# A change to a kernel

A Trainium2 kernel in Tile. Each change is traced through the code before it is run; then its result is given, and at the end why.

## The inputs

From the reference program:

~~~python
kernel_name = 'mk_xattn_ffn_d4_seqx_r4_9437e5'
~~~

The reference program's inputs, by name, type and shape:

~~~text
x: float32 [16, 256, 256]
ctx_1024: float32 [16, 256, 256]
mask_BxS2_ik0: int32 [16, 256]
L0_xattn_Wq: float32 [256, 256]
L0_xattn_Wk: float32 [256, 256]
L0_xattn_Wv: float32 [256, 256]
L0_ffn_Wg: float32 [8, 256]
L0_ffn_ln_scale: float32 [8, 256]
L0_ffn_ln_bias: float32 [8, 256]
L0_ffn_W1: float32 [8, 256, 64]
L0_ffn_b1: float32 [8, 64]
L0_ffn_W2: float32 [8, 64, 256]
L0_ffn_b2: float32 [8, 256]
L1_xattn_w_q: float32 [256, 256]
L1_xattn_w_kv: float32 [256, 512]
L1_xattn_w_proj: float32 [256, 256]
L1_xattn_b_proj: float32 [256]
L1_xattn_g_x: float32 [256]
L1_xattn_b_x: float32 [256]
L1_xattn_g_kv: float32 [256]
L1_xattn_b_kv: float32 [256]
L1_ffn_Wg: float32 [256, 16]
L1_ffn_W1: float32 [16, 256, 1024]
L1_ffn_A1: float32 [16, 256, 16]
L1_ffn_B1: float32 [16, 16, 1024]
L1_ffn_W2: float32 [16, 1024, 256]
L1_ffn_A2: float32 [16, 1024, 16]
L1_ffn_B2: float32 [16, 16, 256]
L2_xattn_Wq: float32 [256, 256]
L2_xattn_bq: float32 [256]
L2_xattn_Wk: float32 [256, 256]
L2_xattn_bk: float32 [256]
L2_xattn_Wv: float32 [256, 256]
L2_xattn_bv: float32 [256]
L2_xattn_Wo: float32 [256, 256]
L2_xattn_bo: float32 [256]
L2_ffn_ln1_w: float32 [256]
L2_ffn_c_attn_w: float32 [256, 768]
L2_ffn_c_proj_w: float32 [256, 256]
L2_ffn_ln2_w: float32 [256]
L2_ffn_router_w: float32 [256, 8]
L2_ffn_w1: float32 [256, 4096]
L2_ffn_w2: float32 [4096, 256]
L3_xattn_g1: float32 [256]
L3_xattn_b1: float32 [256]
L3_xattn_g2: float32 [256]
L3_xattn_b2: float32 [256]
L3_xattn_Wq: float32 [256, 512]
L3_xattn_Wkv: float32 [256, 1024]
L3_xattn_Wout: float32 [512, 256]
L3_xattn_bout: float32 [256]
L3_ffn_weight: float32 [256, 256]
L3_ffn_bias: float32 [256]
~~~

## The kernel

This version passes the check below. Parts that the changes do not touch are left out, as marked.

~~~python
from contextlib import ExitStack, contextmanager
import ml_dtypes
import numpy as np
import concourse.bass as bass
import concourse.tile as tile
from concourse import bass_isa, mybir
F32 = mybir.dt.float32
BF16 = mybir.dt.bfloat16
BF = ml_dtypes.bfloat16
I32 = mybir.dt.int32
U32 = mybir.dt.uint32
AF = mybir.ActivationFunctionType
# ... lines 13 to 16 left out
P = 128
B = 16
S = 256
D = 256
NI = S // P
NC = D // P
# ... lines 23 to 36 left out
class Stack:
# ... lines 38 to 48 left out
    def side(self, n=10**6, keep=0):
        for _ in range(min(n, len(self.sides) - keep)):
            self.sides.pop(0)()
    def side_sums(self):
        if self.ps_side is not None:
            return self.tile(self.ps_side, [P, 2, S], "side")
        pool, tag = self.ps_spare
        return self.tile(pool, [P, 2, NI, S], tag)[:, 0]
    def name(self, what):
        self.uid += 1
        return f"{what}_{self.uid}"
    @contextmanager
    def psum(self, big, out, one):
        with ExitStack() as ctx:
            pool = lambda name, bufs: ctx.enter_context(
                self.tc.tile_pool(name=self.name(name), bufs=bufs, space=bass.MemoryType.PSUM)
# ... lines 65 to 67 left out
    def tile(self, pool, shape, tag, dtype=F32):
        return pool.tile(shape, dtype, tag=tag, name=self.name(tag))
# ... lines 70 to 98 left out
    def loaded(self, key, shape, dtype=F32):
        t = self.tile(self.keep, shape, key, dtype)
        self.nc.scalar.dma_start(t, self.a[key])
        return t
    def load_rows(self, first, behind):
        nc = self.nc
        for b in range(first, behind):
            t = self.tile(self.keep, [P, NI, D], f"x{b}")
            nc.sync.dma_start(t, self.a["x"][b].rearrange("(i p) d -> p i d", p=P))
            self.x.append(t)
    def context(self, pool, b):
        t = self.tile(pool, [P, NI, D], "ctx")
        self.nc.sync.dma_start(t, self.a["ctx_1024"][b].rearrange("(i p) d -> p i d", p=P))
        return t
    def column(self, pool, key, n):
        t = self.tile(pool, [P, n], key)
        self.nc.sync.dma_start(t, self.a[key])
        return t
    def row(self, pool, key, n=D):
        t = self.tile(pool, [1, n], key)
        self.nc.sync.dma_start(t, self.a[key])
        return t
    def row_all(self, pool, key, n=D):
        t = self.tile(pool, [P, n], key)
        self.nc.sync.dma_start(t, self.a[key].partition_broadcast(P))
        return t
    def matrix(self, pool, src, tag, n):
        t = self.tile(pool, [P, src.shape[0] // P, n], tag)
        self.nc.sync.dma_start(t, src.rearrange("(c p) n -> p c n", p=P))
        return t
    def mean_var(self, pool, src, tag):
# ... lines 130 to 132 left out
        for i in range(NI):
            nc.vector.bn_stats(st[:, i, :], src[:, i, :])
# ... lines 135 to 147 left out
    def centred(self, pool, src, mv, r, tag):
        t = self.tile(pool, [P, NI, D], tag)
        self.centre(t, src, mv, r)
        return t
    def centre(self, into, src, mv, r):
        for i in range(NI):
            self.nc.vector.tensor_scalar(
                into[:, i, :], src[:, i, :], mv[:, i, 0:1], r[:, i : i + 1], ALU.subtract, ALU.mult
            )
    def transposed(self, src, dst, scale=None, shift=None, ps=None):
# ... lines 158 to 160 left out
        for c in range(NC):
            for i in range(NI):
                nc.tensor.transpose(
                    ps[:, c, i * P : (i + 1) * P], src[:, i, c * P : (c + 1) * P], self.ident
# ... lines 165 to 215 left out
    def attention16(self, plan, *, after=None, **how):
# ... lines 217 to 219 left out
        with ExitStack() as ctx:
            pool = lambda name, bufs: ctx.enter_context(
                tc.tile_pool(name=self.name(name), bufs=bufs, reuse_waits="tile")
            )
            self.att1, self.att, self.att3 = pool("a1", 1), pool("a2", 2), pool("a3", 3)
# ... lines 225 to 229 left out
            with tc.manual_schedule(engines=ALL):
# ... lines 231 to 239 left out
                at = lambda b: work[b] if 0 <= b < B else None
                lags = [lag for step in plan for _, lag in step]
                for it in range(-max(lags), B - min(lags)):
                    if self.ready and self.ready.asked <= it + 4 < B:
                        self.fetches += self.ready.fetched(it + 4)
                    for s in range(8):
                        self.scores(at(it), at(it + 1), s)
# ... lines 247 to 251 left out
                        for piece, lag in plan[s]:
                            if piece == "chores":
                                for _ in range(min(3, len(self.chores)) if it >= 0 else 0):
                                    self.chores.pop(0)()
                            elif at(it + lag):
                                getattr(self, "do_" + piece.rstrip("0123"))(at(it + lag), *map(int, piece[len(piece.rstrip("0123")):]))
                        if at(it + 1) or at(it - 2):
# ... lines 259 to 284 left out
    def do_results(self, w):
        if self.ready:
            if "results" not in w:
                w["results"] = self.ready.combine(w["b"])
            for _ in range(3):
# ... lines 290 to 308 left out
    def do_q(self, w, t=None):
# ... lines 310 to 315 left out
        ps = self.half(w, "psq", how["wq"], w["xT"], t)
# ... lines 317 to 329 left out
    def do_k(self, w, t):
        nc, how = self.nc, self.how
        ps = self.half(w, "psk", how["wk"], w["cT"], t)
# ... lines 333 to 339 left out
    def half(self, w, key, m, src, t):
        if t == 0:
            w[key] = self.tile(self.ps_1, [P, 2, S], "ps1")
        for c in range(NC):
            self.nc.tensor.matmul(
                w[key][:, t, :], m[:, c, t * P : (t + 1) * P], src[:, c, :], start=c == 0, stop=c == NC - 1
            )
        return w[key]
    def half_of_rows(self, w, key, src, m, i):
        if i == 0:
            w[key] = self.tile(self.ps_1, [P, NI, D], "ps1")
        for c in range(NC):
            self.nc.tensor.matmul(
                w[key][:, i, :], src[:, c, i * P : (i + 1) * P], m[:, c, :], start=c == 0, stop=c == NC - 1
            )
        return w[key]
    def do_v(self, w, i):
        nc, how = self.nc, self.how
        ps = self.half_of_rows(w, "psv", w["cT"], how["wv"], i)
# ... lines 359 to 362 left out
        into, part = v[:, :, :, 0:16], heads(ps)
        if how.get("relu"):
            nc.scalar.activation(into, part, AF.Relu)
        else:
            nc.scalar.copy(into, part)
    def scores(self, we, wm, s):
        nc, causal, masked, scale = self.nc, self.is_causal, self.masked, self.how["scale"]
        t, e, jj = s // 4, s // 2 % 2, s % 2
        rows = lambda j: slice(32 * j, 32 * j + (32 if e else 16))
        group = lambda j: slice(32 * j, 32 * j + 32)
# ... lines 373 to 376 left out
        for i in range(NI):
            at = slice(i * P, (i + 1) * P)
            for u in range(2):
                if we:
# ... lines 381 to 383 left out
                    nc.tensor.matmul(
                        pe[:, u, i, lo:S], k[rows(j), t, at], q[rows(j), t, lo:S], start=True, stop=False
                    )
                if wm:
# ... lines 388 to 390 left out
                    nc.tensor.matmul(
                        pm[:, u, i, 0:hi], q[rows(j), t, at], k[rows(j), t, 0:hi], start=True,
                        stop=not (causal or masked),
                    )
                if we:
                    j = 2 * jj + u
                    sel = self.sel[:, e, :] if not masked else we["fill"][:, e, at]
# ... lines 398 to 406 left out
            if wm and causal:
                for g in range(4):
                    for u in range(2):
                        rows_of = group(2 * (1 - jj) + u)
                        nc.tensor.matmul(
                            pm[:, u, i, at], self.parts[rows_of, g], self.causal[rows_of, g], start=False, stop=g == 3
# ... lines 413 to 428 left out
        if wm:
            into = wm["max"][:, t, :, 2 * (1 - jj) : 2 * (1 - jj) + 2, e, 0].rearrange("p i u -> p u i")
            if causal:
                for i in range(NI):
                    nc.vector.tensor_reduce(
                        into[:, :, i], pm[:, :, i, 0 : (i + 1) * P], AX.X, ALU.max, negate=True
                    )
            else:
                nc.vector.tensor_reduce(into, pm, AX.X, ALU.max, negate=True)
# ... lines 438 to 448 left out
        ps = self.tile(self.ps_1, [P, S], "ps1", BF16)
# ... lines 450 to 472 left out
    def do_quotients(self, w, t):
        nc = self.nc
        if t == 0:
            w["o"] = self.tile(self.att1, [P, NI, D], "o")
        ps = self.tile(self.ps_1, [P, NI, 2, P], "ps1")
# ... lines 478 to 480 left out
        ps = ps.rearrange("p i e (j r) -> p i (e j) r", r=32)
# ... lines 482 to 500 left out
        ps = self.half_of_rows(w, "pso", w["oT"], self.how["wo"], i)
# ... lines 502 to 504 left out
    def weights16(self, name, out=True):
        keys = ("wq", "wk", "wv") + (("wo",) if out else ())
        return {k: self.matrix(self.aw, self.a[name + k], k, D) for k in keys}
# ... lines 508 to 517 left out
    def attention64(self, *, after, **how):
        nc, tc = self.nc, self.tc
        self.how, self.after = how, after
        plan = [[(p[:-2], int(p[-2:])) for p in step.split()] for step in self.PLAN64]
        with ExitStack() as ctx:
            pool = lambda name, bufs, **kw: ctx.enter_context(
                tc.tile_pool(name=self.name(name), bufs=bufs, reuse_waits="tile", **kw)
            )
            space = dict(space=bass.MemoryType.PSUM)
            self.att1, self.att, self.pTs = pool("a1", 1), pool("a2", 2), pool("a4", 4)
            self.ps_m, self.ps_t, self.ps_1 = pool("ps_m", 2, **space), pool("ps_t", 1, **space), pool("ps_1", 3, **space)
            with tc.manual_schedule(engines=ALL):
                work = [{"b": b, "P": {}, "PT": {}, "oT": None} for b in range(B)]
                at = lambda b: work[b] if 0 <= b < B else None
                self.ps_spare, self.v_free = (self.ps_m, "psm"), (2,)
                self.ready.standing(self.att1)
                for it in range(-3, B + 3):
                    if self.ready.asked <= it + 3 < B:
                        self.fetches += self.ready.fetched(it + 3)
                    for s in range(8):
                        self.side(2 if it < 0 else 10**6)
                        for piece, lag in plan[s]:
                            name = piece.rstrip("0123")
                            if piece == "chores":
                                for _ in range(min(3, len(self.chores))):
# ... lines 543 to 546 left out
                            elif at(it + lag):
                                getattr(self, name + "64")(at(it + lag), *map(int, piece[len(name) :]))
# ... lines 549 to 564 left out
    def results64(self, w):
        if "results" not in w:
            w["results"] = self.ready.combine(w["b"])
        for _ in range(2):
# ... lines 569 to 579 left out
    def half64(self, m, src, t):
        ps = self.tile(self.ps_1, [P, 2, S], "ps1")
        for u in range(2):
            for c in range(NC):
                self.nc.tensor.matmul(
                    ps[:, u, :], m[:, c, (2 * t + u) * P : (2 * t + u + 1) * P], src[:, c, :],
# ... lines 586 to 593 left out
    def scores64(self, w, t):
        q, k = w["q"], w["k"]
        pm = w["pm", t] = self.tile(self.ps_m, [P, 2, NI, S], "psm")
        for i in range(NI):
            for u in range(2):
                rows = slice(HD * u, HD * u + HD)
# ... lines 600 to 605 left out
        p, pm = self.tile(self.pTs, [P, 2, NI, S], "P"), w.pop(("pm", t))
# ... lines 607 to 623 left out
        ps = self.tile(self.ps_t, [P, NI, S], "pst")
# ... lines 625 to 641 left out
    def p64(self, w, i):
        nc, xs, wo = self.nc, self.x[w["b"]][:, i, :], self.how["wo"]
        ps = self.tile(self.ps_1, [P, D], "ps1")
# ... lines 645 to 647 left out
    def weights64(self, pool):
        return {k: self.tile(pool, [P, 4 if k == "wo" else NC, D if k == "wo" else HN * HD], k) for k in ("wq", "wk", "wv", "wo")}
# ... lines 650 to 653 left out
    def layer0(self):
        nc, tc, a = self.nc, self.tc, self.a
        with ExitStack() as ctx:
            own = ctx.enter_context(tc.tile_pool(name="l0", bufs=1))
            w = self.weights16("L0_", out=False)
            r = Routed(self, own, e=8, k=1, run=8, hidden=64, gate="L0_wg", tag="L0")
            t = {}
            def weights(one):
                t["w1"] = self.tile(one, [P, NC, 8, 64], "w1")
                for c in range(NC):
                    nc.sync.dma_start(t["w1"][:, c], a["L0_w1"][:, c * P : (c + 1) * P, :].rearrange("e p h -> p e h"))
                for key in ("ls", "lb"):
                    t[key] = self.tile(one, [P, NC, 8], key)
                    nc.sync.dma_start(t[key], a["L0_" + key].rearrange("(c p) e -> p c e", p=P))
                t["b1"] = self.tile(one, [64, 8], "b1")
                nc.sync.dma_start(t["b1"], a["L0_b1"])
                nc.sync.dma_start(r.w2[0:64], a["L0_w2"].rearrange("e h d -> h e d"))
                nc.sync.dma_start(r.w2[64:65], a["L0_b2"])
            def scaled(one):
                both = self.tile(one, [P, 8, NC * 64 + 1], "w1b")
                nc.vector.memset(both, 0.0)
                for c in range(NC):
                    nc.vector.tensor_tensor(
                        both[:, :, c * 64 : (c + 1) * 64], t["w1"][:, c], bcast(t["ls"][:, c], 2, 64), ALU.mult
                    )
                ps = self.tile(self.ps_1, [64, 8], "ps1")
                for e in range(8):
                    for c in range(NC):
                        nc.tensor.matmul(
                            ps[:, e : e + 1], t["w1"][:, c, e, :], t["lb"][:, c, e : e + 1],
                            start=c == 0, stop=c == NC - 1,
                        )
                nc.vector.tensor_tensor(both[0:64, :, NC * 64], ps, t["b1"], ALU.add)
                nc.sync.dma_start(r.w1.rearrange("(e p) n -> p e n", p=P), both)
            def after(b, rows):
                mv = self.mean_var(self.att, rows, "i")
                rs = self.rstd(self.att, mv, "i", True)
                yield
                xn = self.centred(self.att, rows, mv, rs, "rn")
                yield
                yield from r.route(self.att, b, xn)
            self.begin1()
            with tc.tile_pool(name="l0w", bufs=1) as one:
                load = lambda first: lambda: self.load_rows(first, min(first + 4, B))
                clear, *zeros = r.clear(one)
                self.chores += [load(4), r.constants, clear, r.begin, lambda: weights(one), load(8)]
                self.chores += [load(12), self.load1, *zeros]
                for n, fill in enumerate(self.ahead1.fills()):
                    self.chores.insert(8 + 2 * n, fill)
                self.chores.insert(10, lambda: scaled(one))
                self.attention16("L0", relu=True, scale=0.25, after=after, later=self.ahead1, rows=lambda: self.load_rows(1, 4), **w)
            self.next_weights = {k: self.matrix(self.aw, a["L1_" + k], k, D) for k in ("wq", "wo")}
            with self.low_rank1():
                r.experts(AF.Gelu, head=(14, 10), each=1, keep=10, sides=True)
    def begin1(self):
        self.held1 = ExitStack()
        self.right = lambda name, bufs, held=self.held1: held.enter_context(
            self.tc.tile_pool(name=name, bufs=bufs, side="right")
        )
        one, a = self.right("l1a", 1), self.a
        w = {k: self.tile(one, [P, NC, D], k) for k in ("wk", "wv")}
        scale, shift = self.tile(one, [P, 2], "gkv"), self.tile(one, [P, 2], "bkv")
        def load1():
            for k in ("wk", "wv"):
                self.nc.sync.dma_start(w[k], a["L1_" + k].rearrange("(c p) n -> p c n", p=P))
            self.nc.sync.dma_start(scale, a["L1_gkv"])
            self.nc.sync.dma_start(shift, a["L1_bkv"])
        self.load1 = load1
        self.ahead1 = Ahead(self, self.right, "L1", **w, norm=True, scale=scale, shift=shift, masked=True)
    @contextmanager
    def low_rank1(self):
        nc, a = self.nc, self.a
        own = self.right("l1", 1)
        r = self.routed1 = Routed(self, own, e=16, k=4, run=4, hidden=1024, gate="L1_wg", tag="L1")
        with ExitStack() as held:
            lora = self.right("lora", 3, held)
            def load(e):
                def go():
                    nc.sync.dma_start(r.w2[:, e], a["L1_w2"][e].rearrange("(f p) d -> p f d", p=P))
                return go
            def low_rank(e, half):
# ... lines 735 to 765 stand in the diff
            pieces.insert(6, r.begin)
            sums = [low_rank(e, half) for e in range(4) for half in range(2)]
            self.sides += [sums[0][0], sums[1][0]]
            for n, (_, first, second) in enumerate(sums):
                if n % 2 == 0:
                    self.sides.append(load(n // 2))
                self.sides += [*pieces[:2], *(read for read, *_ in sums[n + 2 : n + 3]), first, second]
                del pieces[:2]
            self.sides += pieces
            yield
    def layer1(self):
        r, w = self.routed1, self.next_weights
        with self.held1:
            self.held2 = ExitStack()
            pool = lambda name, bufs: self.held2.enter_context(self.tc.tile_pool(name=name, bufs=bufs))
            one = pool("l2x", 1)
            kv = {k: self.matrix(self.aw, self.a["L2_" + k], k, D) for k in ("wk", "wv")}
            self.ahead2 = Ahead(
                self, pool, "L2", **kv, k_add=self.column(one, "L2_bk", 2), v_add=self.row_all(one, "L2_bv")
            )
            with self.tc.tile_pool(name="l1x", bufs=1) as own:
                col = lambda key: self.column(own, key, 2)
                def after(b, rows):
                    mv = self.mean_var(self.att, rows, "i")
                    rs = self.rstd(self.att, mv, "i")
                    yield
                    xn = self.centred(self.att, rows, mv, rs, "rn")
                    yield
                    yield from r.route(self.att, b, xn)
                self.attention16(
                    "L1", scale=0.25, q_twice=True, q_scale=col("L1_gx"), q_shift=col("L1_bx"), masked=True,
                    o_add=self.row_all(own, "L1_bo"), after=after, ahead=self.ahead1, later=self.ahead2, **w,
                )
            w = self.next_weights = {k: self.matrix(self.aw, self.a["L2_" + k], k, D) for k in ("wq", "wo")}
            r.experts(AF.Gelu_apprx_tanh, head=(8, 4), sides=True)
    def layer2_attention(self):
        w = self.next_weights
        with self.held2, self.tc.tile_pool(name="l2a", bufs=1) as own:
            self.attention16(
                "L2", scale=0.25, q_add=self.column(own, "L2_bq", 2), o_add=self.row_all(own, "L2_bo"),
                ahead=self.ahead2, banks=(3, 1, 1), **w,
            )
    def layer2_ffn(self, loads, w3):
        nc, tc, a = self.nc, self.tc, self.a
        with ExitStack() as ctx:
            own = ctx.enter_context(tc.tile_pool(name="l2", bufs=1))
            w = self.weights16("L2f_")
            ln1 = self.column(own, "L2f_ln1", 2)
            r = Routed(
                self, own, e=8, k=2, run=8, hidden=512, gate="L2f_wg", tag="L2", scale=self.column(own, "L2f_ln2", 2),
                w1=a["L2f_w1"],
            )
            def load(e):
                def go():
                    at = slice(e * 512, e * 512 + 512)
                    nc.sync.dma_start(r.w2[:, e], a["L2f_w2"][at, :].rearrange("(f p) d -> p f d", p=P))
                return go
            self.chores += [r.constants, *(load(e) for e in range(3)), r.begin, *(load(e) for e in range(3, 8)), *loads]
            def after(b, rows):
                mv = self.mean_var(self.att, rows, "i")
                rs = self.rstd(self.att, mv, "i")
                yield
                xn = self.centred(self.att, rows, mv, rs, "rn")
                nc.gpsimd.tensor_tensor(self.x[b], self.x[b], rows, ALU.add)
                yield
                yield from r.route(self.att, b, xn)
            self.held3 = ExitStack()
            pool = lambda name, bufs: self.held3.enter_context(self.tc.tile_pool(name=name, bufs=bufs, side="right"))
            one = pool("l3x", 1)
            col = lambda key: self.column(one, key, 2)
            self.ahead3 = Ahead(
                self, pool, "L3", wk=w3["wk"], wv=w3["wv"], norm=True, scale=col("L3_g2"), shift=col("L3_b2"),
            )
            self.attention16(
                "L2f", own=True, causal=True, scale=0.25, q_twice=True, q_scale=ln1, inner=True, after=after,
                later=self.ahead3, **w
            )
            r.experts(AF.Gelu, head=(12, 7), each=1, keep=24, sides=True)
    def layer3_attention(self, w):
        nc, a = self.nc, self.a
        with self.held3, self.tc.tile_pool(name="l3", bufs=1) as own:
            col = lambda key: self.column(own, key, 2)
# ... lines 848 to 864 left out
    def fp8_scale(self, pool, sums, amax, tag):
        nc = self.nc
        row = self.tile(sums, [P, 2, S], "ps1")[0:1, 0, 0:P]
# ... lines 868 to 875 left out
    def fp8_rounded(self, pool, src, s, s20, dst, n):
        nc = self.nc
        t, big = self.tile(pool, [P, NC, n], "t8"), self.tile(pool, [P, NC, n], "big8")
        nc.scalar.activation(big, src, AF.Copy, scale=s20)
        nc.scalar.activation(t, src, AF.Copy, scale=s)
# ... lines 881 to 885 left out
    def layer3(self, out, w):
        nc, tc = self.nc, self.tc
        with ExitStack() as ctx:
# ... lines 889 to 891 left out
            wt, bias = self.tile(one, [P, NC, D], "w"), self.tile(one, [3, D], "bias")
# ... lines 893 to 895 left out
            wq = self.tile(one, [P, NC, D], "wq8", BF16)
            def scaled(sums, values, tag):
                n = values.shape[-1]
                ps = self.tile(sums, [P, 2, S], "ps1")[:, 0, 0:n]
# ... lines 900 to 906 left out
            def rounded():
# ... lines 908 to 914 left out
                self.fp8_rounded(one, wt, both[:, 0:1], both[:, 1:2], wq, D)
# ... lines 916 to 920 left out
            sums, ps_1 = (ctx.enter_context(tc.tile_pool(name=n, bufs=b, **space)) for n, b in (("pss", 2), ("psq", 4)))
            with tc.manual_schedule(engines=ALL):
                x_max = self.tile(one, [P, 1], "x_max")
                nc.vector.tensor_reduce(x_max, self.x_maxes, AX.X, ALU.max)
                s, inv = self.fp8_scale(one, sums, x_max, "x")
# ... lines 926 to 930 left out
                three = scaled(sums, three, "x")
                nc.vector.tensor_scalar(bias, bias, three[0:3, 0:1], ws[0:3, 0:1], ALU.mult, ALU.mult)
                bias3 = self.tile(one, [3, D], "bias3", BF16)
                for n in range(3):
                    part = self.tile(one, [3, D], f"part{n}", BF16)
# ... lines 936 to 938 left out
                    at = self.ident[0:3, n : n + 1]
                    if n == 0:
                        nc.vector.tensor_scalar(bias3, part, at, None, ALU.mult)
                    else:
                        nc.vector.scalar_tensor_tensor(bias3, part, at, bias3, ALU.mult, ALU.add)
# ... lines 944 to 948 left out
                for b in range(B):
                    ps = self.tile(ps_1, [P, NI, D], "psq")
# ... lines 951 to 958 left out
                    o = self.tile(two, [P, NI, D], "o16", BF16)
# ... lines 960 to 962 left out
    def run(self, out):
        self.load_rows(0, 1)
        self.constants()
        self.sent = self.tile(self.dram, [8 * Routed.region, D], "sent")
        self.results = self.tile(self.dram, [Routed.most * P, D], "results")
# ... lines 968 to 970 left out
        with self.tc.tile_pool(name="l3w", bufs=1) as pool:
# ... lines 972 to 974 left out
class Ahead:
    def __init__(self, stack, pool, name, *, wk, wv, norm=False, scale=None, shift=None, k_add=None, v_add=None, masked=False):
        s = self.s = stack
        self.one, self.two, self.four = (pool(what, n) for what, n in (("ahead1", 1), ("ahead2", 2), ("ahead4", 4 if norm else 3)))
# ... lines 979 to 1041 left out
    def turn(self, w):
        w["cT"] = self.s.tile(self.two, [P, NC, S], "cT")
        self.s.transposed(w["ctx"], w["cT"], self.scale, self.shift, self.s.side_sums())
    def keys(self, w, h):
# ... lines 1046 to 1049 left out
        ps = s.side_sums()
# ... lines 1051 to 1065 left out
    def values(self, w):
        s, nc = self.s, self.s.nc
        ps = s.side_sums()
# ... lines 1069 to 1075 left out
        into, part = v[:, :, :, 0:16], heads(ps)
        if self.v_add is not None:
            nc.vector.tensor_tensor(into, part, heads(bcast(self.v_add, 1, NI)), ALU.add)
        else:
            nc.scalar.copy(into, part)
        (nc.scalar if self.v_add is None else nc.sync).dma_start(self.v[w["b"]], v)
    def values64(self, w, i):
        s, nc = self.s, self.s.nc
        v = w["v"] = w.get("v", s.vs[s.v_free[w["b"] % len(s.v_free)]].rearrange("p i h d -> p i (h d)"))
        ps = s.side_sums().rearrange("p u n -> p (u n)")
# ... lines 1086 to 1090 left out
class Routed:
    rows = B * S
    region = rows + P
    most = 132
    def __init__(self, stack, pool, *, e, k, run, hidden, gate, tag, scale=None, w1=None):
# ... lines 1096 to 1101 left out
        self.tiles = self.rows * k * run // e // P + (run - 1 if self.by_choice else 0)
# ... lines 1103 to 1110 left out
        if self.small:
            self.w2 = tile([hidden + 1, run, D], "rw2")
        else:
            self.w2 = tile([P, run, self.nf, D], "rw2")
        self.wg = tile([P, NC, e], "rwg")
        self.c, self.todo = {}, [(self.wg, s.a[gate].rearrange("(c p) e -> p c e", p=P))]
        def load(key, shape, dtype=F32, part=None):
            t = self.c[key] = tile(shape, key, dtype)
            src = s.a[f"{key}_{tag}"] if f"{key}_{tag}" in s.a else s.a[key]
            self.todo.append((t, src if part is None else src[:, 0:part]))
# ... lines 1121 to 1137 left out
    def constants(self):
        for t, src in self.todo:
            self.nc.sync.dma_start(t, src)
    def begin(self):
        self.nc.vector.tensor_copy(self.next, self.c["c_base"])
    def clear(self, pool):
        z = self.s.tile(pool, [P, 4, D], "zeros")
        into = self.s.results.rearrange("(p r) d -> p r d", p=P)
# ... lines 1146 to 1149 left out
        def some(r):
            return lambda: [self.nc.sync.dma_start(into[:, r + n : r + n + 4, :], z) for n in (0, 4) if r + n < self.most]
        return [first, *(some(r) for r in range(0, self.most, 8))]
    def route(self, pool, b, xn):
# ... lines 1154 to 1183 left out
        here = slice(NI * b, NI * (b + 1))
# ... lines 1185 to 1190 left out
        ps = s.tile(s.ps_1, [P, 3, run], "ps1")
# ... lines 1192 to 1211 left out
        def put(i, j):
            def go():
# ... lines 1214 to 1218 left out
                if self.scatters:
                    s.tc.declare_no_dep(go, group=self.group, reason="each row has a place of its own")
# ... lines 1221 to 1241 left out
    def ends(self, pool):
# ... lines 1243 to 1245 left out
        rows, whole = tile([P, run], "rows"), tile([P, run], "whole", I32)
# ... lines 1247 to 1251 left out
        sums, end = tile([P, run, run], "sums"), tile([P, run], "end")
        tt(sums, bcast(n, 1, run), c["c_upto"], ALU.mult)
        nc.vector.tensor_reduce(end, sums, AX.X, ALU.add)
# ... lines 1255 to 1264 left out
        expert, before, most = tile("expert"), tile("before"), tile("most")
# ... lines 1266 to 1280 left out
    def indices(self, pool, rows, n, end):
# ... lines 1282 to 1284 left out
        shift, edge, more = tile([P, run], "shift"), tile([P, run], "edge"), tile([P, run], "more")
# ... lines 1286 to 1297 left out
        if self.by_choice:
            def of(x, tag):
# ... lines 1300 to 1304 left out
            shift = of(shift, "of_shift")
            yield
            edge = of(edge, "of_edge")
            yield
            more = of(more, "of_more")
# ... lines 1310 to 1314 left out
        at = tile(list(pos.shape), "at")
        tt(at, pos, edge, ALU.is_ge)
        tt(at, at, more, ALU.mult)
        yield
        tt(at, at, shift, ALU.add)
        tt(at, at, pos, ALU.add)
        nc.vector.tensor_copy(index, at)
        yield
    def experts(self, func, head=(0, 0), each=0, keep=0, sides=False):
        s, nc, tc, a = self.s, self.nc, self.s.tc, self.s.a
        run, hidden = self.run, self.hidden
        w2 = self.w2.rearrange("p e d -> p (e d)") if self.small else self.w2.rearrange("p e f d -> p (e f d)")
        unit = hidden if self.small else NC * hidden
        eng = mybir.EngineType
        why = "worked out from counts of rows, which bound it"
# ... lines 1330 to 1333 left out
        with ExitStack() as ctx:
# ... lines 1335 to 1347 left out
            both = s.tile(one, [P, 3], "both")
# ... lines 1349 to 1364 left out
            def registers(t):
                if t % 8 == 0:
                    at = slice(t, min(t + 8, P))
                    _, r = nc.values_load_multi_w_load_instructions(
                        regs[:, 0, at], engines=[eng.SP], min_val=0, max_val=far,
                        skip_runtime_bounds_check_because=why,
                    )
                    _, p = nc.values_load_multi_w_load_instructions(
                        regs[:, 1, at], engines=[eng.PE], min_val=0, max_val=most,
                        skip_runtime_bounds_check_because=why,
                    )
                    _, w = nc.values_load_multi_w_load_instructions(
                        regs[:, 2, at], engines=[eng.SP], min_val=0, max_val=w1_most,
# ... lines 1378 to 1381 left out
            def load(start):
                x = s.tile(eight, [P, D], "ex")
                go = nc.sync.dma_start(x, self.sent[bass.ds(start, P), :]).ins
                for put in self.scatters:
                    tc.add_manual_dep(go, put.name, DATA, reason="rows of any scatter")
                return x
            def load_w1(at):
                ws = []
                for g in range(self.groups):
                    ws.append(s.tile(w1s, [P, self.w1.shape[-1]], "ew1"))
                    nc.sync.dma_start(ws[-1], self.w1[bass.ds(at + g * P, P), :])
# ... lines 1393 to 1403 left out
            def hiddens(t, ws, xT):
# ... lines 1405 to 1414 left out
                for g, w in enumerate(ws):
                    ph = s.tile(ps, [P, 4, P], "psh")
                    for f in range(4):
                        for c in range(NC):
                            at = c * self.wide + f * P
                            nc.tensor.matmul(
                                ph[:, f, :], w[:, at : at + P], xT[:, c, :], start=c == 0, stop=c == NC - 1
# ... lines 1422 to 1424 left out
            def result(into, place, hT):
                py = s.tile(ps1, [P, D], "psy")
                if self.small:
                    nc.tensor.matmul(py, hT, w2[:, bass.ds(place * 4, D)], start=True, stop=True)
                else:
                    for f in range(self.nf):
                        nc.tensor.matmul(
                            py, hT[:, f, :], w2[:, bass.ds(place + f * D, D)], start=f == 0, stop=f == self.nf - 1
                        )
                y = s.tile(four, [P, D], "ey")
                nc.scalar.copy(y, py)
                nc.scalar.dma_start(self.results[into, :], y)
# ... lines 1437 to 1448 left out
            for t in range(many):
# ... lines 1450 to 1466 left out
                result(slice(t * P, (t + 1) * P), places[t], hT.pop(t))
# ... lines 1468 to 1473 left out
            with tc.If(more > many):
# ... lines 1475 to 1482 left out
                nc.vector.tensor_scalar(late[:, 1, :], expert, float(unit), None, ALU.mult)
                nc.vector.tensor_scalar(late[:, 2, :], expert, float(w1_unit), None, ALU.mult)
                with tc.For_i(0, left, 1) as t:
                    start = nc.values_load(late[:, 0, bass.ds(t, 1)], engines=[eng.SP], max_val=far, **limits)
                    place = nc.values_load(late[:, 1, bass.ds(t, 1)], engines=[eng.PE], max_val=most, **limits)
                    at = nc.values_load(late[:, 2, bass.ds(t, 1)], engines=[eng.SP], max_val=w1_most, **limits)
                    result(bass.ds((t + many) * P, P), place, hiddens(0, load_w1(at), turned(load(start))))
            s.ready = self
    def standing(self, pool):
        self.turns = []
        for u in range(2):
            y = self.s.tile(pool, [P, NI, self.slots, D], f"fetched{u}")
            if not self.by_choice:
                self.nc.vector.memset(y, 0.0)
            self.turns.append(y)
        for b in range(self.asked):
            for go in self.fetched(b):
                go()
    def fetched(self, b):
        def fetch(i, j):
            return lambda: self.nc.gpsimd.indirect_dma_start(
                out=self.turns[b % 2][:, i, j, :], out_offset=None, in_=self.results,
                in_offset=bass.IndirectOffsetOnAxis(ap=self.index[:, NI * b + i, j : j + 1], axis=0),
                bounds_check=self.all_tiles * P - 1, oob_is_err=False,
            )
        return [fetch(i, j) for i in range(NI) for j in range(self.slots)]
    def combine(self, b):
        nc, y, xs = self.nc, self.turns[b % 2], self.s.x[b]
        if self.k == 1:
            yield nc.vector.tensor_tensor(xs, y[:, :, 0, :], xs, ALU.add)
            return
        for i in range(NI):
            for j in range(self.slots):
                yield nc.vector.scalar_tensor_tensor(
                    xs[:, i, :], y[:, i, j, :], self.gates[:, NI * b + i, j : j + 1], xs[:, i, :],
                    ALU.mult, ALU.add,
                )
def split(w):
    w = w.reshape(*w.shape[:-1], 2, 2, 4, 16)
    return np.swapaxes(w, -3, -2).reshape(*w.shape[:-4], 256)
def columns(v):
    return np.ascontiguousarray(v.reshape(-1, P).T)
def laid_out(i):
    i = {k: np.asarray(v) for k, v in i.items()}
    a = {k: i[k] for k in ("x", "ctx_1024", "mask_BxS2_ik0")}
    place = np.arange(P) % 32
    a["c_ident"] = np.eye(P, dtype=np.float32)
    a["c_ident_b"] = a["c_ident"].astype(BF)
    a["c_odd"] = (place >= 16).astype(np.float32)[:, None]
    a["c_sel_col"] = np.stack([(place // 3 == e).astype(np.float32) for e in range(2)], 1)
    a["c_sel_max"] = np.repeat(a["c_sel_col"][:, :, None], P, 2).astype(BF)
    is_fill = (place >= FILL_ROW) & (place < FILL_ROW + 3)
    a["c_fill_ones"] = np.repeat(is_fill[:, None], P, 1).astype(BF)
    fill, col = 4.0 * MASK_FILL, np.zeros(P, np.float32)
    for n in range(3):
        part = float(np.float32(fill).astype(BF))
        col[place == FILL_ROW + n] = part
        fill -= part
    a["c_fill_col"] = col[:, None]
    above = np.arange(P)[None, :] > np.arange(P)[:, None]
    parts = lambda m: np.tile(m.reshape(4, 32, P).swapaxes(0, 1), (4, 1, 1)).astype(BF)
    a["c_parts"], a["c_causal"] = parts(np.eye(P)), parts(np.where(above, CAUSAL_FILL, 0.0))
    every = lambda x: np.broadcast_to(np.asarray(x, np.float32), (P, *np.shape(x)))
    for tag, (e, k, run) in {"L0": (8, 1, 8), "L1": (16, 4, 4), "L2": (8, 2, 8)}.items():
        a[f"c_below_{tag}"] = every(np.tril(np.ones((run, run)), -1))
        a[f"c_upto_{tag}"] = every(np.tril(np.ones((run, run))))
    a["c_before"] = np.triu(np.ones((P, P)), 1).astype(BF)
    a["c_ones_b"] = np.ones((P, P), BF)
    a["c_jk"] = every(np.arange(2))
    a["c_base"] = every(np.arange(8) * Routed.region)
    a["c_p"] = np.arange(P, dtype=np.float32)[:, None]
    a["c_tile_no"] = np.arange(Routed.most, dtype=np.float32)[None]
    a["L0_wq"], a["L0_wk"] = split(i["L0_xattn_Wq"].T), split(i["L0_xattn_Wk"].T)
    a["L0_wv"] = i["L0_xattn_Wv"].T
    a["L0_wg"], a["L0_ls"], a["L0_lb"] = i["L0_ffn_Wg"].T, i["L0_ffn_ln_scale"].T, i["L0_ffn_ln_bias"].T
    a["L0_w1"], a["L0_b1"] = i["L0_ffn_W1"], i["L0_ffn_b1"].T
    a["L0_w2"], a["L0_b2"] = i["L0_ffn_W2"], i["L0_ffn_b2"][None]
    a["L1_wq"], a["L1_wk"] = split(i["L1_xattn_w_q"]), split(i["L1_xattn_w_kv"][:, :D])
    a["L1_wv"], a["L1_wo"] = i["L1_xattn_w_kv"][:, D:], i["L1_xattn_w_proj"]
    a["L1_bo"] = i["L1_xattn_b_proj"]
# ... lines 1563 to 1570 stand in the diff
    a["L2_bv"], a["L2_bo"] = i["L2_xattn_bv"], i["L2_xattn_bo"]
    qkv = i["L2_ffn_c_attn_w"]
    a["L2f_wq"], a["L2f_wk"], a["L2f_wv"] = split(qkv[:, :D]), split(qkv[:, D : 2 * D]), qkv[:, 2 * D :]
    a["L2f_wo"] = i["L2_ffn_c_proj_w"]
    a["L2f_ln1"], a["L2f_ln2"] = columns(i["L2_ffn_ln1_w"]), columns(i["L2_ffn_ln2_w"])
    a["L2f_wg"], a["L2f_w2"] = i["L2_ffn_router_w"], i["L2_ffn_w2"]
    a["L2f_w1"] = i["L2_ffn_w1"].reshape(NC, P, 8, 512).transpose(2, 1, 0, 3).reshape(8 * P, NC * 512)
    a["L3_wq"], a["L3_wk"] = i["L3_xattn_Wq"], i["L3_xattn_Wkv"][:, :512]
    a["L3_wv"], a["L3_wo"] = i["L3_xattn_Wkv"][:, 512:], i["L3_xattn_Wout"]
    for k in ("g1", "b1", "g2", "b2"):
        a["L3_" + k] = columns(i["L3_xattn_" + k])
    a["L3_bo"] = i["L3_xattn_bout"][None]
    a["L3_w"], a["L3_bias"] = i["L3_ffn_weight"].T, i["L3_ffn_bias"][None]
    return {k: np.ascontiguousarray(v) for k, v in a.items()}
def kernel(**inputs):
    import concourse.bacc as bacc
    from concourse.bass_utils import run_bass_kernel_spmd
    nc = bacc.Bacc("TRN2", target_bir_lowering=False, num_devices=1)
    arrays = {f"in_{k}": v for k, v in laid_out(inputs).items()}
    aps = {
        k[3:]: nc.dram_tensor(k, v.shape, mybir.dt.from_np(v.dtype), kind="ExternalInput").ap()
        for k, v in arrays.items()
    }
    out = nc.dram_tensor("out", (B, S, D), F32, kind="ExternalOutput").ap()
    with tile.TileContext(nc) as tc, ExitStack() as ctx:
        Stack(ctx, tc, aps).run(out)
    r = run_bass_kernel_spmd(nc, [arrays], core_ids=[0])
    return r.results[0]["out"]
~~~

## The check

Each version is built for the chip and then run in the instruction-level simulator with its race detector on. The run must end, and the outputs must be finite and agree with the reference within bounds. A version can fail by a data race, a semaphore race, a deadlock, NaN or inf, wrong values, a read of memory that it has not written, or a refusal by the build. The simulator fills memory that was never written with NaN and refuses most reads of bytes that still belong to an earlier tile. Tile gives a tile its slot at its first write; tiles of one tag take their slots in the order in which the code first writes them, while other ready work may be reordered; a deadlock over slots is found when the kernel is built. The race detector takes semaphore waits and drains, with what follows from them, as order. Queue order serves between TensorE's matmuls and transposes, except in the row-tile case below; on another engine it does not order a compute instruction's write after an earlier compute instruction's read, whatever the distance. It also counts as data races, when nothing orders them, two engines on one PSUM bank and 32-partition quadrant, reads included; two matmuls from different row tiles of one tiling mode into one bank and quadrant; and two Pool instructions in which different Q7 cores both read or both write the same 16 partitions, the cores being counted from each operand's start partition. A wait on an engine's compute instruction covers its earlier compute instructions. Most reads of SBUF or PSUM bytes last written under another tensor's name are refused, padding included.

## Change 1, to the kernel above

~~~diff
--- before.py
+++ after.py
@@ -735,31 +735,33 @@
                 at = slice(half * 512, half * 512 + 512)
                 t = {}
                 def read():
-                    for key, n, src in (
-                        ("a1", D, a["L1_a1t"][e]), ("b1", 512, a["L1_b1"][e, :, at]),
-                        ("a2", 512, a["L1_a2t"][e, :, at]), ("b2", D, a["L1_b2"][e]),
-                    ):
-                        t[key] = self.tile(lora, [16, n], key)
-                        nc.sync.dma_start(t[key], src)
+                    low = t["low"] = self.tile(lora, [2 * 32, 1152], "low")
+                    nc.sync.dma_start(low, a["L1_low"][2 * e + half])
                     t["w1"] = self.tile(lora, [P, NC, 512], "w1")
                     nc.sync.dma_start(t["w1"], a["L1_w1"][e, :, at].rearrange("(c p) f -> p c f", p=P))
                 def first():
+                    ps = [self.side_sums() for _ in range(NC)]
                     for c in range(NC):
-                        ps = self.side_sums().rearrange("p u n -> p (u n)")
-                        nc.tensor.matmul(ps, t["a1"][:, c * P : (c + 1) * P], t["b1"], start=True, stop=True)
+                        of = t["low"][32 * c : 32 * c + 16]
+                        nc.tensor.matmul(
+                            ps[c].rearrange("p u n -> p (u n)"), of[:, 0:P], of[:, P : P + 512], start=True, stop=True
+                        )
+                    for c in range(NC):
                         into = t["w1"][:, c, :]
-                        nc.vector.tensor_tensor(into, ps, into, ALU.add)
+                        nc.vector.tensor_tensor(into, ps[c].rearrange("p u n -> p (u n)"), into, ALU.add)
                     row = (2 * e + half) * P
                     nc.sync.dma_start(r.w1[row : row + P, :], t["w1"].rearrange("p c f -> p (c f)"))
                 def second():
-                    for f in range(0, 4, 2):
-                        ps = self.side_sums()
+                    ps = [self.side_sums() for _ in range(2)]
+                    for f in range(2):
                         for u in range(2):
+                            of = t["low"][32 * u : 32 * u + 16]
                             nc.tensor.matmul(
-                                ps[:, u, :], t["a2"][:, (f + u) * P : (f + u + 1) * P], t["b2"], start=True, stop=True
+                                ps[u][:, f, :], of[:, 640 + f * P : 640 + f * P + P], of[:, 896:1152], start=True, stop=True
                             )
-                        into = r.w2[:, e, 4 * half + f : 4 * half + f + 2, :]
-                        nc.vector.tensor_tensor(into, ps, into, ALU.add)
+                    for u in range(2):
+                        into = r.w2[:, e, 4 * half + 2 * u : 4 * half + 2 * u + 2, :]
+                        nc.vector.tensor_tensor(into, ps[u], into, ALU.add)
                 return read, first, second
             r.constants()
             pieces, self.sides = self.sides, []
@@ -1563,8 +1565,15 @@
     for k in ("g_x", "b_x", "g_kv", "b_kv"):
         a["L1_" + k.replace("_", "")] = columns(i["L1_xattn_" + k])
     a["L1_wg"], a["L1_w1"], a["L1_w2"] = i["L1_ffn_Wg"], i["L1_ffn_W1"][:4], i["L1_ffn_W2"][:4]
-    a["L1_a1t"], a["L1_b1"] = i["L1_ffn_A1"][:4].transpose(0, 2, 1), i["L1_ffn_B1"][:4]
-    a["L1_a2t"], a["L1_b2"] = i["L1_ffn_A2"][:4].transpose(0, 2, 1), i["L1_ffn_B2"][:4]
+    low = np.zeros((4, 2, 2, 32, 1152), np.float32)
+    for h in range(2):
+        for n in range(2):
+            at = slice(512 * h + 256 * n, 512 * h + 256 * n + 256)
+            low[:, h, n, 0:16, 0:128] = i["L1_ffn_A1"][:4, P * n : P * n + P, :].transpose(0, 2, 1)
+            low[:, h, n, 0:16, 128:640] = i["L1_ffn_B1"][:4, :, 512 * h : 512 * h + 512]
+            low[:, h, n, 0:16, 640:896] = i["L1_ffn_A2"][:4, at, :].transpose(0, 2, 1)
+            low[:, h, n, 0:16, 896:] = i["L1_ffn_B2"][:4]
+    a["L1_low"] = low.reshape(8, 64, 1152)
     a["L2_wq"], a["L2_wk"] = split(i["L2_xattn_Wq"]), split(i["L2_xattn_Wk"])
     a["L2_wv"], a["L2_wo"] = i["L2_xattn_Wv"], i["L2_xattn_Wo"]
     a["L2_bq"], a["L2_bk"] = columns(split(i["L2_xattn_bq"])), columns(split(i["L2_xattn_bk"]))
~~~

### Trace

1. The hunks in order.
- `read`: the four tiles `a1`, `b1`, `a2`, `b2` of pool `lora` become one tile `low`, [64, 1152] F32, with one DMA from `a["L1_low"][2 * e + half]`. The `w1` load stays.
- `first`: two `side_sums()` tiles are taken together. Matmul c reads partitions 32c..32c+15 and writes `ps[c]`; two adds on `nc.vector` follow, then the same DMA to `r.w1`.
- `second`: two `side_sums()` tiles. The loop is f outside, u inside, writing `ps[u][:, f, :]`; two adds go into `r.w2`.
- Host: `L1_a1t`, `L1_b1`, `L1_a2t`, `L1_b2` are replaced by `L1_low`, (8, 64, 1152).

2. Is the host packing indexed as the kernel reads it? `low` is (4, 2, 2, 32, 1152), axes e, h, n, row, column. `reshape(8, 64, 1152)` makes the first index 2e+h and the partition 32n+row, matching `[2 * e + half]` and `32 * c`. The last piece, e=3, half=1, takes index 7 of 8. The columns are 0:128 for A1, 128:640 for B1, 640:896 for A2 and 896:1152 for B2, widths 128+512+256+256 = 1152. Each right-hand side has shape (4, 16, width): `A1[:4, P*n:P*n+P, :].transpose(0, 2, 1)` is (4, 16, 128), and the A2 slice of 256 rows gives (4, 16, 256). All assignments fit.

3. Does `first` still compute the same product? Before, c used A1 columns c*P..c*P+P against B1 of this half. Now c=0 reads partitions 0..15 with n=0, and c=1 reads 32..47 with n=1, whose A1 block is P..2P. `of[:, P : P + 512]` is columns 128:640, B1 of half h. The output is [128, 512], added into `t["w1"][:, c, :]`. Equal term by term.

4. `second` changes its order. Before, block f+u went to `r.w2` index 4*half+f+u. Now u=0 covers A2 columns 512h..512h+255 and u=1 covers 512h+256..512h+511. The stationary slice for f=1 is 768:896, inside the A2 part. For half=1, u=1, f=1 the A2 rows are 512+256+128 = 896..1023, and `into` starts at 4+2 = 6, so f=1 lands at index 7, rows 7*128 = 896. For half=0, u=0, f=0 it is index 0. B2 sits in both partition groups, so both u read the whole factor. The values agree.

5. Are the operands legal? Both operands of each matmul start at the same partition, 0 or 32, with K=16. The Trainium skill's TensorE page allows row tiles at 0/32/64/96 taken from where the operands start. Output sizes are 512 fp32 = 2048 B and 256 fp32 = 1024 B, each within one bank. The adds have one PSUM and one SBUF input.

6. Do different row tiles now meet in one bank? The skill's PSUM page says two row tiles must not write one bank and quadrant at once. In `first`, row tile 0 writes `ps[0]` and row tile 32 writes `ps[1]`. A `[P, 2, S]` tile is 2*256*4 = 2048 B, one whole bank; the fallback `[P, 2, NI, S]` tile sliced `[:, 0]` takes the first bank of its own pair. Two live tiles never share a bank. In `second`, the trips (f,u) = (0,0), (0,1), (1,0), (1,1) write ps[0], ps[1], ps[0], ps[1], always row tile u into `ps[u]`. Had the index been `ps[f][:, u, :]`, both row tiles would have met in one bank; it is not.

7. Later reuse of a bank by the other row tile: a tile that takes the slot of an earlier `ps` waits for its release, which includes the vector add, and that add waited for the matmuls. That wait is a semaphore between engines, so queue order is not relied upon.

8. Accumulate bits: every matmul is `start=True, stop=True`. The f=1 matmul clears bits of the bank but not the data of f=0, and nothing accumulates. `ps[u]` is read whole after both halves, 2*256 columns, have been written.

9. Unwritten or foreign bytes: one DMA writes all 64 partitions of `low`, the zeros of rows 16..31 included. Matmuls read only rows 0..15 and 48 minus 32, that is 32..47. All are written under the name `low`.

10. Slots of `lora`, three each. The sequence is read0, read1, then read2, first0, second0, read3, first1, second1. read3 takes the slot of `low` 0, whose last reader is second0, already issued before it. Reads for n+2 keep at most three live. Space per slot falls from 1024+2048+2048+1024 = 6144 B to 4608 B.

11. Slots of the side sums: does holding two tiles deadlock? In `first`, even a single slot would progress, since add 0 needs only matmul 0. In `second`, the (0,1) matmul first writes ps[1] while ps[0] still expects (1,0), which stands later on the tensor queue. With two or more slots both are free once the earlier adds finish, and those adds precede. With one slot, kept in program order, it would lock. The `bufs` of `ps_side` inside `experts` and the spare pool are in left-out lines, so this cannot be closed from print.

12. Neighbours on the engines. The adds keep their place before the `r.w1` DMA, and Tile tracks `t["w1"]` through both. `r.w2[:, e]` is loaded by `load(n // 2)`, appended before `second` at even n; the adds of half 0 and half 1 touch indices 0..3 and 4..7. Removed DMAs wrote only the tiles that are gone. No other printed line reads `L1_a1t`, `L1_b1`, `L1_a2t` or `L1_b2`.

13. Weighing. Indices, values, bounds, legality and space all close. The riskiest new access is the pair of row tiles issued back to back, closed by `ps[u][:, f, :]`, which keeps each row tile in its own bank. The single open point is the slot count of the side pool, where one slot would give a deadlock at build. No printed line shows such a count. The forecast is a pass, with deadlock as the main alternative.

Verdict before the run: it passes the check (chance of passing: 80 in 100).

### Result

The version passed the check. It also gave the right result on a Trainium2 chip.

## Why change 1 passed

A near version failed with a data race:

~~~text
PsumBankConflict: PSUM bank conflict (core 0): PE WRITE(side_1438_6019) and the earlier PE WRITE(side_1438_6019) both use PSUM bank 4, partitions 0-31, and nothing orders them: the earlier instruction is PE instruction #3509 and engine PE is only synchronized with PE instructions through #3508. PSUM collision: two Tensor Engine matmuls from different row tiles (stationary operands at SBUF partitions 0 and 32, tiling mode 32x128) write the same PSUM bank quadrant (partitions 0-127 and 0-127) without ordering. The PE array runs different row tiles of one tiling mode concurrently; on trn2 this is NRT error 1004 (PSUM_COLLISION) at 4 or more fp32 columns per matmul and silently wrong sums at 1-2 [cut]
~~~

From that version to this one (the hunks that bear on the fault; one other is left out):

~~~diff
--- before.py
+++ after.py
@@ -736,15 +736,15 @@
                 t = {}
                 def read():
-                    low = t["low"] = self.tile(lora, [P, 2, P + D], "low")
+                    low = t["low"] = self.tile(lora, [2 * 32, 1152], "low")
                     nc.sync.dma_start(low, a["L1_low"][2 * e + half])
                     t["w1"] = self.tile(lora, [P, NC, 512], "w1")
                     nc.sync.dma_start(t["w1"], a["L1_w1"][e, :, at].rearrange("(c p) f -> p c f", p=P))
-                def products(low, sums):
-                    for n in (0, 2, 1, 3):
-                        rows = slice(32 * n, 32 * n + 16)
-                        nc.tensor.matmul(sums[n], low[rows, 0:P], low[rows, P : P + D], start=True, stop=True)
                 def first():
                     ps = [self.side_sums() for _ in range(NC)]
-                    products(t["low"][:, 0, :], [ps[n // 2][:, n % 2, :] for n in range(4)])
+                    for c in range(NC):
+                        of = t["low"][32 * c : 32 * c + 16]
+                        nc.tensor.matmul(
+                            ps[c].rearrange("p u n -> p (u n)"), of[:, 0:P], of[:, P : P + 512], start=True, stop=True
+                        )
                     for c in range(NC):
                         into = t["w1"][:, c, :]
@@ -754,5 +754,10 @@
                 def second():
                     ps = [self.side_sums() for _ in range(2)]
-                    products(t["low"][:, 1, :], [ps[n // 2][:, n % 2, :] for n in range(4)])
+                    for f in range(2):
+                        for u in range(2):
+                            of = t["low"][32 * u : 32 * u + 16]
+                            nc.tensor.matmul(
+                                ps[u][:, f, :], of[:, 640 + f * P : 640 + f * P + P], of[:, 896:1152], start=True, stop=True
+                            )
                     for u in range(2):
                         into = r.w2[:, e, 4 * half + 2 * u : 4 * half + 2 * u + 2, :]
~~~

The riskiest place is where matmuls of two row tiles, with stationary operands at partitions 0 and 32, run next to each other. The PSUM page says different row tiles may not write one bank and quadrant at once, and that software must synchronize them. The rules of the check add that queue order does not serve across row tiles, and the message reports such a pair as unordered.

Here each row tile has its own bank. `first` writes `ps[c]` from `t["low"][32 * c : 32 * c + 16]`, and `second` writes `ps[u][:, f, :]` from rows `32 * u`. A `[P, 2, S]` F32 tile is 2*256*4 = 2048 B, one bank, and live tiles share none.

In the near version `products` put row group n into `ps[n // 2][:, n % 2, :]`. So n=0 (partition 0) and n=1 (partition 32) both wrote `ps[0]`, in different columns of one bank; n=2 and n=3 met in `ps[1]`. The order `(0, 2, 1, 3)` places another matmul between them but orders nothing. The message names partitions 0 and 32, bank 4 and one tile, `side_1438_6019`, with PE only synchronized through #3508. Whether `first` or `second` made that tile is not shown. Its writes were 256 columns wide, above the 4 named for error 1004.

The trace in hindsight. Step 6 decided it: it ran (f,u) over four trips, found row tile u always in `ps[u]`, and named `ps[f][:, u, :]` as the form that would fail, which is close to the near version's fault. One slip: step 9's "48 minus 32, that is 32..47" is bad arithmetic, since 48 minus 32 is 16; the rows read are indeed 32..47. Step 11 rested on left-out lines, the slot count behind `side_sums`. The pass settles that no deadlock arises there; by the step's own argument `second` had more than one slot.

When matmuls with small K are moved to different row groups, list for each one its row start and its PSUM bank and quadrant, and require that no bank and quadrant receives two row starts of one tiling mode without a wait or an explicit drain between them; disjoint columns or a matmul in between do not help.
